# A change to a kernel

A Trainium2 kernel in raw Bass. Each change is traced through the code before it is run; then its result is given, and at the end why.

## The inputs

The reference program's inputs, by name, type and shape:

~~~text
x: float32 [8, 128, 128]
cond_512: float32 [8, 64]
L0_cond_W_dec: float32 [64, 3870]
L0_cond_b_dec: float32 [3870]
L0_cond_V: float32 [30, 128]
L0_ffn_q_w: float32 [128, 128]
L0_ffn_q_b: float32 [128]
L0_ffn_k_w: float32 [128, 64]
L0_ffn_k_b: float32 [64]
L0_ffn_v_w: float32 [128, 64]
L0_ffn_v_b: float32 [64]
L0_ffn_o_w: float32 [128, 128]
L0_ffn_o_b: float32 [128]
L0_ffn_router_w: float32 [128, 8]
L0_ffn_router_b: float32 [8]
L0_ffn_w1: float32 [8, 128, 256]
L0_ffn_b1: float32 [8, 256]
L0_ffn_w2: float32 [8, 256, 128]
L0_ffn_b2: float32 [8, 128]
L1_cond_k_aff_w: float32 [128, 64]
L1_cond_k_aff_b: float32 [128]
L1_cond_k_w: float32 [128, 128]
L1_cond_k_b: float32 [128]
L1_cond_o_aff_w: float32 [128, 64]
L1_cond_o_aff_b: float32 [128]
L1_cond_o_w: float32 [128, 128]
L1_cond_o_b: float32 [128]
L1_ffn_router_w: float32 [8, 128]
L1_ffn_w1: float32 [8, 128, 512]
L1_ffn_w2: float32 [8, 512, 128]
~~~

## The kernel

This version passes the check below. Parts that the changes do not touch are left out, as marked.

~~~python
from contextlib import ExitStack
import concourse.bass as bass
from concourse import mybir
BATCH, SEQ, D = 8, 128, 128
TOK = BATCH * SEQ
HALF = 512
HALVES = TOK // HALF
PER_HALF = HALF // SEQ
COND = 64
RANK = 30
HEADS, KPH = 16, 4
GROUPS = HEADS // 4
E = 8
CHUNKS = (256 // 128, 512 // 128)
H1, D1 = 16, D // 16
NEAR = H1 // 2 + 1
MOE_SCALE = 0.3
DEMOD_EPS = 1e-8
TOP_EPS = 1e-8
F32 = mybir.dt.float32
FR = mybir.dt.float32r
F16 = mybir.dt.float16
ALU = mybir.AluOpType
ACT = mybir.ActivationFunctionType
AX = mybir.AxisListType
def columns(*fields):
    at, found = 0, {}
    for name, width in fields:
        found[name] = (at, at + width)
        at += width
    return found, at
ROWS = 32
COND_AT, COND_W = columns(("cond", ROWS), ("ubias", 128), ("kaff", D), ("oaff", D), ("wdec", ROWS * D))
QKV = 3 * HEADS * KPH
PROJ_AT, PROJ_W = columns(("vt", 128), ("w", QKV), ("bias", QKV), ("one", 1), ("mq", 1), ("mk", 1), ("vrep", 128), ("ident", 128))
CONST_AT, CONST_W = columns(
    ("ident", 128), ("wk", D), ("wk_t", D), ("wo_t", D), ("kb", D), ("ow", D), ("rw0", E), ("rw1", E),
    ("rb", BATCH * E), ("rank", BATCH * E), ("b1", E * CHUNKS[0]), ("ob0", 1), ("ob1", 1))
JOBS = [(layer, e, half) for layer in range(2) for e in range(E) for half in range(HALVES)]
CHUNK_LIST = [(j, fc) for j, (layer, _, _) in enumerate(JOBS) for fc in range(CHUNKS[layer])]
FIRST_CHUNK = {j: c for c, (j, fc) in enumerate(CHUNK_LIST) if fc == 0}
END_CHUNK = {j: c + 1 for c, (j, fc) in enumerate(CHUNK_LIST)}
JOBS_PER_LAYER = E * HALVES
WARM_UP = 14
B2_AFTER = (0, 1)
LAG = 2
def program(nc, cond_pack, proj_pack, x_t, const_pack, sel_pack, w_layer0, w_layer1, out):
    with ExitStack() as ctx:
        def sb(name, shape, dt=F32):
            return ctx.enter_context(nc.sbuf_tensor(name, shape, dt))
        def sem(name):
            return ctx.enter_context(nc.semaphore(name))
        bank = [ctx.enter_context(nc.psum_tensor(f"bank{i}", [128, 512], F32)) for i in range(8)]
        early = sb("early", [128, COND_W])
        condp = early[0:COND + 1, :]
        ao = early[:, 0:TOK]
        projp = sb("projp", [128, PROJ_W])
        g = sb("g", [128, 3, 512])
# ... lines 59 to 63 left out
        def C(name):
            a, b = CONST_AT[name]
            return const[:, a:b]
        def PP(name):
            a, b = PROJ_AT[name]
            return projp[:, a:b]
        def CP(name):
            a, b = COND_AT[name]
            return condp[:, a:b]
        ones_at = sb("ones_at", [128, GROUPS, 32])
        zeros = sb("zeros", [128, 512], F16)
        eps = sb("eps", [128, 1])
        ident16 = sb("ident16", [128, 128], F16)
# ... lines 77 to 90 left out
        negm = sb("negm", [128, 2, GROUPS, 128], F16)
        rz = sb("rz", [128, SEQ])
        newton = sb("newton", [128, SEQ])
        xhs = sb("xhs", [128, TOK])
        mo = sb("mo", [128, TOK])
        mo_hi = sb("mo_hi", [128, TOK], FR)
        mo_lo = sb("mo_lo", [128, TOK], FR)
# ... lines 98 to 106 left out
        parts = sb("parts", [128, BATCH, 2 * E], FR)
        comb_t = sb("comb_t", [16, HALVES, HALF], FR)
        style = sb("style", [128, 2, BATCH])
        style2 = sb("style2", [128, 2, BATCH])
        wsq = sb("wsq", [128, 2, D])
        demod_step = sb("demod_step", [128, 2 * BATCH])
        demod = sb("demod", [128, 2, BATCH])
        wmod = sb("wmod", [128, BATCH, D])
        kx2 = val[:, 0:4, :].rearrange("p a b -> p (a b)").rearrange("p (b c) -> p b c", b=BATCH)
        gram = val[:, 4:6, :].rearrange("p t (s h) -> p t s h", s=H1)
        amat = val[:, 6:8, :].rearrange("p i (t s h) -> p i t s h", t=2, s=H1)
        dots = early[:, 0:2 * NEAR * D]
        att_t = early[:, 2 * NEAR * D:2 * NEAR * D + 2 * SEQ].rearrange("p (i c) -> p i c", i=2)
        diag = g[:, 0:2, :].rearrange("p a b -> p (a b)").rearrange("p (b c) -> p b c", b=BATCH)
        prod = probs[:, :, :, :].rearrange("p i a b -> p i (a b)")
        small = sb("small", [128, 2, 2, 2, H1])
        def view(t, first, dims):
            a = t[:, ...] if not isinstance(t, bass.AP) else t
            return bass.AP(tensor=a.tensor, offset=a.offset + first, ap=[list(a.ap[0]), *[list(x) for x in dims]])
        def u_copy(blk, n):
            return (urep[:, :, blk, :].rearrange("p b (c k) -> p b c k", c=4)[:, :, :, 4 * n:4 * n + 4],
                    view(bank[4 + n], 0, [[1, BATCH], [32, 4], [128, 4]]))
        ld_proj, ld_cond, ld_x, ld_const = sem("ld_proj"), sem("ld_cond"), sem("ld_x"), sem("ld_const")
        ld_w = [sem("ld_w_even"), sem("ld_w_odd")]
        stored = sem("stored")
        zeros_made, consts_made, sel_done = sem("zeros_made"), sem("consts_made"), sem("sel_done")
        wstack_mm, wstack_done = sem("wstack_mm"), sem("wstack_done")
        u_mm, u_rows, u_tr, u_done, u_copied = sem("u_mm"), sem("u_rows"), sem("u_tr"), sem("u_done"), sem("u_copied")
        style_mm, ubias_done, style_done = sem("style_mm"), sem("ubias_done"), sem("style_done")
        demod_mm, demod_log, demod_read, demod_done, diag_done = (
            sem("demod_mm"), sem("demod_log"), sem("demod_read"), sem("demod_done"), sem("diag_done"))
        wmod_mm, wmod_done, wsq_done, val_clear = sem("wmod_mm"), sem("wmod_done"), sem("wsq_done"), sem("val_clear")
        t_mm, t_hi, t_done = sem("t_mm"), sem("t_hi"), sem("t_done")
        proj_mm, k_hi, k_done, v_done, hs_done = sem("proj_mm"), sem("k_hi"), sem("k_done"), sem("v_done"), sem("hs_done")
        q_mm, q_hi, s1_mm, mx_done = sem("q_mm"), sem("q_hi"), sem("s1_mm"), sem("mx_done")
        negm_mm, q_done, s2_mm, exp_done = sem("negm_mm"), sem("q_done"), sem("s2_mm"), sem("exp_done")
        av_mm, log_done, inv_done, ao_done = sem("av_mm"), sem("log_done"), sem("inv_done"), sem("ao_done")
        mo_mm, mo_done, mo_split = sem("mo_mm"), sem("mo_done"), sem("mo_split")
        rt_mm, rt_sub, rt_exp, parts_done = sem("rt_mm"), sem("rt_sub"), sem("rt_exp"), sem("parts_done")
        parts_tr, comb_done, comb_two, b2_mm, acc_init = (
            sem("parts_tr"), sem("comb_done"), sem("comb_two"), sem("b2_mm"), sem("acc_init"))
        w_done, h_mm, gelu_done, hi_done, lo_done, y_mm = (
            sem("w_done"), sem("h_mm"), sem("gelu_done"), sem("hi_done"), sem("lo_done"), sem("y_mm"))
        cb_mm, cb_read, weighted_done, acc_done, x1_done = (
            sem("cb_mm"), sem("cb_read"), sem("weighted_done"), sem("acc_done"), sem("x1_done"))
        kx_dup = sem("kx_dup")
        kx_mm, kx_done, sub_done, soft_exp, a_done, prod_near, prod_far = (
            sem("kx_mm"), sem("kx_done"), sem("sub_done"), sem("soft_exp"), sem("a_done"), sem("prod_near"), sem("prod_far"))
        att_mm, att_read = sem("att_mm"), sem("att_read")
        out_done, mo_tile, mo_tile_read, acc_zero = sem("out_done"), sem("mo_tile"), sem("mo_tile_read"), sem("acc_zero")
        dve_chain, pool_chain = sem("dve_chain"), sem("pool_chain")
        block = ctx.enter_context(nc.Block())
        def weight_slot(k):
            return 512 * (k % 6) if k < E else 1024 * ((k - E + 1) % 3)
        def slot_free(k):
            if k < E:
                return k - 6 if k >= 6 else None
            return {0: 3, 1: 5, 2: 7}.get(k - E, k - 3)
        UNITS = [(kind, half, i) for half in range(HALVES)
                 for kind, n in (("k", GROUPS), ("v", half), ("hs", 1)) for i in range(n)]
        PROJ_BANKS = [3, 4, 5, 6, 7]
        def unit_free(u):
            kind = UNITS[u][0]
            n = sum(1 for x in UNITS[:u + 1] if x[0] == kind)
            return {"k": k_done, "v": v_done, "hs": hs_done}[kind], n
        @block.sync
        def _(sp):
# ... lines 174 to 178 left out
            for k in range(2 * E):
# ... lines 180 to 184 left out
                sp.dma_start(raw[:, k % 2, 0:width], w[:, e, :]).then_inc(ld_w[k % 2], 16)
            for half in range(HALVES):
                sp.wait_ge(out_done, half + 1)
                sp.dma_start(out[:, half * HALF:(half + 1) * HALF],
                             xhs[:, half * HALF:(half + 1) * HALF]).then_inc(stored, 16)
            sp.wait_ge(stored, 16 * HALVES)
        @block.tensor
        def _(pe):
            def mm(dst, lhs, rhs, start=True, stop=True, **kw):
                return nc.tensor.matmul(dst, lhs, rhs, start=start, stop=stop, **kw)
            pe.wait_ge(zeros_made, 1)
            for _ in range(WARM_UP):
                mm(bank[7][:], zeros[:, 0:128], zeros[:])
            pe.wait_ge(ld_cond, 16)
            a = COND_AT["wdec"][0]
# ... lines 200 to 223 left out
            for u, (kind, half, i) in enumerate(UNITS):
# ... lines 225 to 228 left out
                dst = bank[PROJ_BANKS[u % len(PROJ_BANKS)]]
                tokens = slice(half * HALF, (half + 1) * HALF)
                if kind == "k":
                    m = mm(dst[:], wst[:, 1, 128 * i:128 * (i + 1)], ts[:, tokens])
                elif kind == "v":
                    for b in range(BATCH):
                        m = mm(dst[:, 64 * b:64 * (b + 1)], ts[:, SEQ * b:SEQ * (b + 1)], wc[:, 128:192])
                else:
                    m = mm(dst[:], vst[:], ts[:, tokens])
                m.then_inc(proj_mm, 1)
# ... lines 239 to 243 left out
            def queries(b):
                if b >= 2:
                    pe.wait_ge(q_done, b - 1)
                for G in range(GROUPS):
                    m = mm(bank[1 + b % 2][:, 128 * G:128 * (G + 1)], wst[:, 0, 128 * G:128 * (G + 1)],
                           ts[:, SEQ * b:SEQ * (b + 1)], start=G == 0, stop=False, skip_group_check=True)
                m.then_inc(q_mm, 1)
            def first_scores(b, r):
                if b >= 1:
                    pe.wait_ge(exp_done, 4 * (b - 1) + r + 1)
                rows = slice(32 * r, 32 * r + 8)
                for G in range(GROUPS):
                    m = mm(bank[3 + r][:, 128 * G:128 * (G + 1)], hi16[rows, b % 2, 128 * G:128 * (G + 1)],
                           kop[rows, G, SEQ * b:SEQ * (b + 1)], tile_position=(32 * r, 0))
                m.then_inc(s1_mm, 1)
            queries(0)
# ... lines 260 to 264 left out
            def minus_max(b):
                pe.wait_ge(mx_done, 4 * (b + 1))
                for G in range(GROUPS):
                    m = mm(bank[1 + b % 2][:, 128 * G:128 * (G + 1)], negm[:, b % 2, G, :], ident16[:],
                           start=False, stop=G == GROUPS - 1, skip_group_check=True)
                m.then_inc(negm_mm, 1)
            def sums(b, G):
                cols = slice(128 * G, 128 * (G + 1))
                flags = dict(start=G == 0, stop=G == GROUPS - 1, skip_group_check=True)
                for r in range(4):
                    h = 4 * G + r
                    mm(bank[7][32 * r:32 * r + 32, 0:SEQ], val[:, b, 32 * h:32 * h + 32],
                       probs[:, b % 2, r, cols], tile_position=(0, 32 * r), **flags)
                for r in range(4):
                    m = mm(bank[0][32 * r:32 * r + 32, 0:SEQ], ones_at[:, G, :],
                           probs[:, b % 2, r, cols], tile_position=(0, 32 * r), **flags)
                if G == GROUPS - 1:
                    m.then_inc(av_mm, 1)
            def output_projection(half):
                pe.wait_ge(ao_done, PER_HALF * (half + 1))
                pe.wait_ge(ld_const, 32)
                mm(bank[1 + half][:], C("ow"), ao[:, half * HALF:(half + 1) * HALF]).then_inc(mo_mm, 1)
            minus_max(0)
            for b in range(BATCH):
                if b + 1 < BATCH:
                    queries(b + 1)
                pe.wait_ge(q_done, b + 1)
                for r in range(4):
                    rows = slice(32 * r, 32 * r + 32)
                    for G in range(GROUPS):
                        m = mm(bank[3 + r][:, 128 * G:128 * (G + 1)], kop[rows, G, SEQ * b:SEQ * (b + 1)],
                               qop[rows, b % 2, 128 * G:128 * (G + 1)], tile_position=(32 * r, 0))
                    m.then_inc(s2_mm, 1)
                if b + 1 < BATCH:
                    pe.wait_ge(q_hi, b + 2)
                if b + 1 < BATCH:
                    for r in range(4):
                        first_scores(b + 1, r)
                if b >= 1:
                    pe.wait_ge(ao_done, b)
                else:
                    pe.wait_ge(v_done, 1)
                    pe.wait_ge(demod_done, 1)
                pe.wait_ge(exp_done, 4 * (b + 1))
                sums(b, 0)
                sums(b, 1)
                sums(b, 2)
                if b + 1 < BATCH:
                    minus_max(b + 1)
                else:
                    output_projection(0)
                sums(b, 3)
            output_projection(1)
            def route(layer):
                for half in range(HALVES):
                    if layer == 0:
                        pe.wait_ge(mo_done, half + 1)
                    else:
                        pe.wait_ge(mo_tile_read, PER_HALF * (half + 1))
                    if layer == 0 and half == 0:
                        pe.wait_ge(ao_done, BATCH)
                    for t in range(half * PER_HALF, (half + 1) * PER_HALF):
                        m = mm(bank[0][:, E * t:E * (t + 1)], mo[:, SEQ * t:SEQ * (t + 1)], C(f"rw{layer}"))
                m.then_inc(rt_mm, 1)
                if layer == 0:
                    pe.wait_ge(diag_done, 1)
                    for b in range(BATCH):
                        m = mm(bank[5 + b // PER_HALF][:, SEQ * (b % PER_HALF):SEQ * (b % PER_HALF + 1)],
                               C("wk"), diag[:, b, :])
                    m.then_inc(wmod_mm, 1)
                pe.wait_ge(parts_done, layer + 1)
                for half in range(HALVES):
                    for t in range(PER_HALF):
                        m = nc.tensor.transpose(bank[(0, 7)[half]][0:16, 128 * t:128 * (t + 1)],
                                                parts[:, half * PER_HALF + t, :].bitcast(F32), C("ident"))
                    m.then_inc(parts_tr, 1)
            def slots(k, first, count):
                base = weight_slot(k) + 128 * first
                return slice(base, base + 128 * count)
            def first_product(c):
# ... lines 345 to 348 left out
                    if j >= 2:
                        pe.wait_ge(cb_read, j - 1)
                    mm(bank[5 + j % 2][:], sel[:, 128 * e:128 * (e + 1)], comb_t[:, half, :]).then_inc(cb_mm, 1)
                    pe.wait_ge(w_done, k + 1)
                if c >= 3:
                    pe.wait_ge(gelu_done, c - 2)
                tokens = slice(half * HALF, (half + 1) * HALF)
                at = slots(k, fc, 1)
                dst = bank[1 + c % 3][:]
                if layer == 0 and c < 2:
                    pe.wait_ge(mo_done, HALVES)
                mm(dst, w_hi[:, at], mo_hi[:, tokens], stop=False)
                mm(dst, w_hi[:, at], mo_lo[:, tokens], start=False, stop=False)
                mm(dst, w_lo[:, at], mo_hi[:, tokens], start=False).then_inc(h_mm, 1)
            def second_product(c):
                j, fc = CHUNK_LIST[c]
                layer, e, half = JOBS[j]
                k = layer * E + e
                n = CHUNKS[layer]
                if fc == 0 and j >= 2:
                    pe.wait_ge(weighted_done, j - 1)
                pe.wait_ge(lo_done, c + 1)
# ... lines 371 to 375 left out
            def experts(layer):
                first, end = FIRST_CHUNK[layer * JOBS_PER_LAYER], END_CHUNK[(layer + 1) * JOBS_PER_LAYER - 1]
                pe.wait_ge(mo_split, HALVES * (layer + 1))
                pe.wait_ge(comb_done, layer + 1)
                pe.wait_ge(comb_two, layer + 1)
                pe.wait_ge(wmod_done, 1)
                pe.wait_ge(sel_done, 1)
                for c in range(first, end + LAG):
                    if c < end:
                        first_product(c)
                    if c - LAG >= first:
                        second_product(c - LAG)
                    if layer == 0 and c in B2_AFTER:
                        half = B2_AFTER.index(c)
                        if half == 1:
                            pe.wait_ge(acc_init, 1)
                        mm(bank[0][:], selp[:, E * 128:], comb_t[:, half, :].bitcast(F32)).then_inc(b2_mm, 1)
            route(0)
            experts(0)
            for half in range(HALVES):
                pe.wait_ge(x1_done, half + 1)
                if half == 0:
                    pe.wait_ge(wmod_done, 1)
                for b in range(half * PER_HALF, (half + 1) * PER_HALF):
                    m = mm(bank[1 + half][:, SEQ * (b % PER_HALF):SEQ * (b % PER_HALF + 1)],
                           x1[:, SEQ * b:SEQ * (b + 1)], wmod[:, b, :])
                m.then_inc(kx_mm, 1)
            def output(b):
                pe.wait_ge(att_read, b + 1)
                if b >= 2:
                    pe.wait_ge(mo_tile_read, b - 1)
                mm(bank[5 + b % 2][:, 0:SEQ], C("wo_t"), att_t[:, b % 2, :]).then_inc(mo_tile, 1)
            for b in range(BATCH):
                if b >= 2:
                    pe.wait_ge(att_read, b - 1)
                pe.wait_ge(prod_near, b + 1)
                for s in range(H1):
                    if s == NEAR:
                        pe.wait_ge(prod_far, b + 1)
                    m = mm(bank[3 + b % 2][:, 0:128], prod[:, b % 2, 128 * s:128 * (s + 1)], C("ident"),
                           start=s == 0, stop=s == H1 - 1)
                m.then_inc(att_mm, 1)
                if b >= 1:
                    output(b - 1)
            output(BATCH - 1)
            route(1)
            experts(1)
        @block.scalar
        def _(act):
            def activate(dst, src, func, **kw):
                return nc.scalar.activation(dst, src, func, **kw)
            nc.scalar.preload_act_table_set("natural_log_exp_and_others")
            act.wait_ge(u_mm, 2)
            activate(urows[:, 512:1024], bank[2][:], ACT.Copy).then_inc(u_rows, 1)
            act.wait_ge(u_tr, 8)
            for blk in range(4):
                ins = activate(*u_copy(blk, 1), ACT.Copy)
            ins.then_inc(u_copied, 1)
            act.wait_ge(ubias_done, 1)
            for b in range(BATCH):
                if b % PER_HALF == 0:
                    act.wait_ge(t_mm, b // PER_HALF + 1)
                activate(ts[:, SEQ * b:SEQ * (b + 1)],
                         bank[1 + b // PER_HALF][:, SEQ * (b % PER_HALF):SEQ * (b % PER_HALF + 1)],
                         ACT.Identity, bias=ubias[:, b:b + 1]).then_inc(t_hi, 1)
            nk = 0
            for u, (kind, half, i) in enumerate(UNITS):
                src = bank[PROJ_BANKS[u % len(PROJ_BANKS)]][:]
                if kind == "hs":
                    continue
                act.wait_ge(proj_mm, u + 1)
                if kind == "k":
                    if nk >= 2:
                        act.wait_ge(k_done, nk - 1)
                    activate(hi16[:, nk % 2, :], src, ACT.Copy).then_inc(k_hi, 1)
                    nk += 1
                else:
                    act.wait_ge(val_clear, 1)
                    for G in range(GROUPS):
                        ins = activate(view(val[:], (128 + KPH) * G, [[512, BATCH], [32, 4], [1, KPH]]),
                                       view(src, 4 * KPH * G, [[HEADS * KPH, BATCH], [KPH, 4], [1, KPH]]), ACT.Copy)
                    ins.then_inc(v_done, 1)
            def query_parts(b):
                act.wait_ge(q_mm, b + 1)
                if b < 2:
                    act.wait_ge(k_done, GROUPS * HALVES)
                else:
                    act.wait_ge(q_done, b - 1)
                activate(hi16[:, b % 2, :], bank[1 + b % 2][:], ACT.Copy).then_inc(q_hi, 1)
            def inverse_sums(b):
                act.wait_ge(av_mm, b + 1)
                if b >= 1:
                    act.wait_ge(ao_done, b)
                activate(rz[:], bank[0][:, 0:SEQ], ACT.Ln).then_inc(log_done, 1)
                act.wait_ge(log_done, b + 1)
                activate(rz[:], rz[:], ACT.Exp, scale=-1.0).then_inc(inv_done, 1)
            query_parts(0)
            act.wait_ge(demod_mm, 1)
            flat = demod[:].rearrange("p w b -> p (w b)")
            activate(flat, bank[0][:, 32:48], ACT.Ln, bias=eps[:]).then_inc(demod_log, 1)
            act.wait_ge(demod_log, 1)
            activate(flat, flat, ACT.Exp, scale=-0.5).then_inc(demod_read, 1)
            for b in range(BATCH):
                if b + 1 < BATCH:
# ... lines 480 to 482 left out
                for r in range(4):
                    act.wait_ge(s2_mm, 4 * b + r + 1)
                    if b >= 2 and r == 0:
                        act.wait_ge(av_mm, b - 1)
                    activate(probs[:, b % 2, r, :], bank[3 + r][:], ACT.Exp,
                             scale=float(KPH) ** -0.5).then_inc(exp_done, 1)
            inverse_sums(BATCH - 1)
            def soft(q):
                act.wait_ge(sub_done, q + 1)
                pair = amat[:, q % 2, :, :, :].rearrange("p t s h -> p (t s h)")
                activate(pair, pair, ACT.Exp, scale=float(D1) ** -0.5).then_inc(soft_exp, 1)
            def block_output(b):
                act.wait_ge(mo_tile, b + 1)
                activate(mo[:, SEQ * b:SEQ * (b + 1)], bank[5 + b % 2][:, 0:SEQ],
                         ACT.Identity, scale=demod[:, 1, b:b + 1], bias=C("ob1")).then_inc(mo_tile_read, 1)
            def routing(layer):
                act.wait_ge(rt_sub, layer + 1)
                activate(rt[:, 1, :, :], rt[:, 0, :, :], ACT.Exp).then_inc(rt_exp, 1)
            def second_weights(layer):
                act.wait_ge(parts_tr, HALVES * (layer + 1))
                activate(comb_t[:, 1, :], bank[7][0:16, :], ACT.Copy).then_inc(comb_two, 1)
            def experts(layer):
                for c in range(FIRST_CHUNK[layer * JOBS_PER_LAYER], END_CHUNK[(layer + 1) * JOBS_PER_LAYER - 1]):
                    j, fc = CHUNK_LIST[c]
                    _, e, half = JOBS[j]
                    act.wait_ge(h_mm, c + 1)
                    if c >= 3:
                        act.wait_ge(lo_done, c - 2)
                    if layer == 0:
                        a = CONST_AT["b1"][0] + CHUNKS[0] * e + fc
                        activate(g[:, c % 3, :], bank[1 + c % 3][:], ACT.Gelu, bias=const[:, a:a + 1]).then_inc(gelu_done, 1)
                    else:
                        activate(g[:, c % 3, :], bank[1 + c % 3][:], ACT.Gelu).then_inc(gelu_done, 1)
                    act.wait_ge(gelu_done, c + 1)
                    if c >= 3:
                        act.wait_ge(y_mm, c - 2)
                    activate(g_hi[:, c % 3, :], g[:, c % 3, :], ACT.Copy).then_inc(hi_done, 1)
                    if fc == 0:
                        act.wait_ge(cb_mm, j + 1)
                        if j >= 2:
                            act.wait_ge(weighted_done, j - 1)
                        activate(cbs[:, j % 2, :], bank[5 + j % 2][:], ACT.Copy).then_inc(cb_read, 1)
                    if layer == 0 and c in B2_AFTER:
                        half = B2_AFTER.index(c)
                        act.wait_ge(b2_mm, half + 1)
                        activate(acc[:, half * HALF:(half + 1) * HALF], bank[0][:], ACT.Copy).then_inc(acc_init, 1)
            for half in range(HALVES):
                act.wait_ge(mo_mm, half + 1)
                activate(mo[:, half * HALF:(half + 1) * HALF], bank[1 + half][:], ACT.Identity,
                         bias=C("ob0")).then_inc(mo_done, 1)
            routing(0)
            act.wait_ge(wmod_mm, 1)
            for b in range(BATCH):
                ins = activate(wmod[:, b, :], bank[5 + b // PER_HALF][:, SEQ * (b % PER_HALF):SEQ * (b % PER_HALF + 1)],
                               ACT.Copy, scale=style[:, 0, b:b + 1])
            ins.then_inc(wmod_done, 1)
            second_weights(0)
            experts(0)
            for half in range(HALVES):
                act.wait_ge(kx_done, half + 1)
                rows = kx2[:, half * PER_HALF:(half + 1) * PER_HALF, :]
                activate(rows[:, :, 128:256], rows[:, :, 0:128], ACT.Copy).then_inc(kx_dup, 1)
                if half == 0:
                    soft(0)
            for b in range(BATCH):
                if b % 2 == 0 and b + 2 < BATCH:
                    soft(b // 2 + 1)
                act.wait_ge(att_mm, b + 1)
                if b >= 2:
                    act.wait_ge(mo_tile, b - 1)
                activate(att_t[:, b % 2, :], bank[3 + b % 2][:, 0:128], ACT.Copy,
                         scale=style[:, 1, b:b + 1]).then_inc(att_read, 1)
                if b >= 1:
                    block_output(b - 1)
            block_output(BATCH - 1)
            routing(1)
            second_weights(1)
            experts(1)
        @block.vector
        def _(dve):
            v = nc.vector
            linked = [0]
            def link(ins):
                ins.then_inc(dve_chain, 1)
                linked[0] += 1
                dve.wait_ge(dve_chain, linked[0])
            v.memset(zeros[:], 0.0).then_inc(zeros_made, 1)
            v.memset(negm[:], 0.0)
            v.memset(eps[:], DEMOD_EPS)
# ... lines 572 to 579 left out
            dve.wait_ge(wstack_mm, 1)
            link(v.tensor_tensor(wfull[:], bank[3][:, 0:QKV], PP("bias"), ALU.add))
            v.tensor_copy(ident16[:], PP("ident")).then_inc(consts_made, 1)
            dve.wait_ge(u_tr, 8)
# ... lines 584 to 600 left out
            for b in range(BATCH):
                dve.wait_ge(t_hi, PER_HALF * (b // PER_HALF + 1))
                cols = slice(SEQ * b, SEQ * (b + 1))
                ins = v.scalar_tensor_tensor(
                    ts[64:128, cols], bank[1 + b // PER_HALF][64:128, SEQ * (b % PER_HALF):SEQ * (b % PER_HALF + 1)],
                    ubias[64:128, b:b + 1], ts[64:128, cols].bitcast(F32), ALU.add, ALU.subtract)
                if b % PER_HALF == PER_HALF - 1:
                    ins.then_inc(t_done, 1)
            nk = 0
            for u, (kind, half, i) in enumerate(UNITS):
                src = bank[PROJ_BANKS[u % len(PROJ_BANKS)]][:]
                tokens = slice(half * HALF, (half + 1) * HALF)
                if kind == "k":
                    nk += 1
                    dve.wait_ge(k_hi, nk)
                    v.scalar_tensor_tensor(kop[:, i, tokens], hi16[:, (nk - 1) % 2, :], PP("mk"), src,
                                           ALU.mult, ALU.add).then_inc(k_done, 1)
                elif kind == "hs":
                    dve.wait_ge(proj_mm, u + 1)
                    v.tensor_tensor(xhs[:, tokens], src, xT[:, tokens], ALU.add).then_inc(hs_done, 1)
            def normalise(b):
                dve.wait_ge(inv_done, b + 1)
                link(v.tensor_tensor(newton[:], bank[0][:, 0:SEQ], rz[:], ALU.mult))
                link(v.scalar_tensor_tensor(newton[:], newton[:], 2.0, rz[:], ALU.subtract, ALU.mult))
                v.scalar_tensor_tensor(ao[:, SEQ * b:SEQ * (b + 1)], bank[7][:, 0:SEQ], -1.0, newton[:],
                                       ALU.mult, ALU.mult).then_inc(ao_done, 1)
            def split_output(layer, half):
                tokens = slice(half * HALF, (half + 1) * HALF)
                if layer == 0:
                    dve.wait_ge(mo_done, half + 1)
                else:
                    dve.wait_ge(mo_tile_read, PER_HALF * (half + 1))
                link(v.tensor_copy(mo_hi[:, tokens], mo[:, tokens]))
                v.tensor_tensor(mo_lo[:, tokens], mo[:, tokens], mo_hi[:, tokens].bitcast(F32),
                                ALU.subtract).then_inc(mo_split, 1)
            def demodulation():
                flat = demod[:].rearrange("p w b -> p (w b)")
                dve.wait_ge(demod_read, 1)
                link(v.tensor_tensor(demod_step[:], flat, flat, ALU.mult))
                link(v.scalar_tensor_tensor(demod_step[:], bank[0][:, 32:48], DEMOD_EPS, demod_step[:], ALU.add, ALU.mult))
                link(v.tensor_scalar(demod_step[:], demod_step[:], -0.5, 1.5, ALU.mult, ALU.add))
                v.tensor_tensor(flat, flat, demod_step[:], ALU.mult).then_inc(demod_done, 1)
                dve.wait_ge(demod_done, 1)
                for b in range(BATCH):
                    ins = v.tensor_scalar(diag[:, b, :], PP("ident"), demod[:, 0, b:b + 1], None, ALU.mult)
                ins.then_inc(diag_done, 1)
            for b in range(BATCH):
                for r in range(4):
                    dve.wait_ge(s1_mm, 4 * b + r + 1)
                    if b >= 2 and r == 0:
                        dve.wait_ge(negm_mm, b - 1)
                    v.tensor_reduce(negm[:, b % 2, :, 32 * r + 16:32 * r + 17],
# ... lines 653 to 661 left out
                    normalise(b - 1)
            dve.wait_ge(ld_const, 32)
            v.tensor_copy(sel[:], selp[:, 0:E * 128]).then_inc(sel_done, 1)
            split_output(0, 0)
            normalise(BATCH - 1)
            def routing(layer):
                wide = [128, BATCH, E]
                logits, p, one, key, two, rest = (rt[:, i, :, :] for i in (2, 1, 3, 4, 5, 6))
                top, inv, most, second, total = (rs[:, i, :, :] for i in (0, 1, 2, 3, 4))
                src = bank[0][:, 0:BATCH * E].rearrange("p (t e) -> p t e", t=BATCH)
                rank = C("rank").rearrange("p (t e) -> p t e", t=BATCH)
                def pick(dst, values, largest):
                    link(v.tensor_tensor(key, values, largest.to_broadcast(wide), ALU.is_equal))
                    link(v.tensor_tensor(key, key, rank, ALU.mult))
                    link(v.tensor_reduce(most, key, AX.X, ALU.max))
                    link(v.tensor_tensor(dst, key, most.to_broadcast(wide), ALU.is_equal))
                dve.wait_ge(rt_mm, layer + 1)
                if layer == 0:
                    link(v.tensor_tensor(logits, src, C("rb").rearrange("p (t e) -> p t e", t=BATCH), ALU.add))
                else:
                    link(v.tensor_copy(logits, src))
                link(v.tensor_reduce(top, logits, AX.X, ALU.max))
                v.tensor_tensor(rt[:, 0, :, :], logits, top.to_broadcast(wide), ALU.subtract).then_inc(rt_sub, 1)
                split_output(layer, 1)
                dve.wait_ge(rt_exp, layer + 1)
                link(v.tensor_reduce(total, p, AX.X, ALU.add))
                link(v.tensor_reduce(top, p, AX.X, ALU.max))
                pick(one, p, top)
                link(v.scalar_tensor_tensor(rest, one, -2.0, p, ALU.mult, ALU.add))
                link(v.tensor_reduce(second, rest, AX.X, ALU.max))
                pick(two, rest, second)
                link(v.tensor_tensor(one, one, two, ALU.add))
                v.tensor_tensor(one, one, p, ALU.mult)
                link(v.tensor_tensor(inv, top, second, ALU.add))
                if layer == 0:
                    link(v.scalar_tensor_tensor(inv, total, TOP_EPS, inv, ALU.mult, ALU.add))
                link(v.reciprocal(inv, inv))
                link(v.tensor_tensor(one, one, inv.to_broadcast(wide), ALU.mult))
                link(v.tensor_copy(parts[:, :, 0:E], one))
                v.tensor_tensor(parts[:, :, E:2 * E], one, parts[:, :, 0:E].bitcast(F32),
                                ALU.subtract).then_inc(parts_done, 1)
                dve.wait_ge(parts_tr, layer * HALVES + 1)
                v.tensor_copy(comb_t[:, 0, :], bank[0][0:16, :]).then_inc(comb_done, 1)
            def weigh(j):
                dve.wait_ge(y_mm, END_CHUNK[j])
                dve.wait_ge(cb_read, j + 1)
                if j >= 2:
                    dve.wait_ge(acc_done, j - 1)
                v.tensor_tensor(weighted[:, j % 2, :], bank[(4, 7)[j % 2]][:], cbs[:, j % 2, :],
                                ALU.mult).then_inc(weighted_done, 1)
            def experts(layer):
                first, end = FIRST_CHUNK[layer * JOBS_PER_LAYER], END_CHUNK[(layer + 1) * JOBS_PER_LAYER - 1]
                for c in range(first, end + LAG):
                    if c < end:
                        dve.wait_ge(hi_done, c + 1)
                        if c >= 3:
                            dve.wait_ge(y_mm, c - 2)
                        v.tensor_tensor(g_lo[:, c % 3, :], g[:, c % 3, :], g_hi[:, c % 3, :].bitcast(F32),
                                        ALU.subtract).then_inc(lo_done, 1)
                    d = c - LAG
                    if first <= d and END_CHUNK[CHUNK_LIST[d][0]] == d + 1:
                        weigh(CHUNK_LIST[d][0])
            routing(0)
# ... lines 725 to 730 left out
            def keys(half):
                dve.wait_ge(kx_mm, half + 1)
                v.tensor_tensor(kx2[:, half * PER_HALF:(half + 1) * PER_HALF, 0:128],
                                bank[1 + half][:].rearrange("p (t c) -> p t c", t=PER_HALF),
                                view(C("kb"), 0, [[0, PER_HALF], [1, 128]]), ALU.add).then_inc(kx_done, 1)
            def scores(q):
                i = q % 2
# ... lines 738 to 779 left out
            for half in range(HALVES):
                tokens = slice(half * HALF, (half + 1) * HALF)
                dve.wait_ge(acc_done, 2 * JOBS_PER_LAYER)
                v.tensor_tensor(xhs[:, tokens], acc[:, tokens], x1[:, tokens], ALU.add).then_inc(out_done, 1)
        @block.gpsimd
        def _(pool):
            p = nc.gpsimd
            p.memset(val[:], 0.0).then_inc(val_clear, 1)
            def split_weights(k):
                if k >= 2 * E:
                    return
                width = 2 * CHUNKS[k // E] * 128
                pool.wait_ge(ld_w[k % 2], 16 * (k // 2 + 1))
                if slot_free(k) is not None:
                    pool.wait_ge(y_mm, END_CHUNK[slot_free(k) * HALVES + HALVES - 1])
                at = slice(weight_slot(k), weight_slot(k) + width)
                p.tensor_copy(w_hi[:, at], raw[:, k % 2, 0:width]).then_inc(pool_chain, 1)
                pool.wait_ge(pool_chain, k + 1)
                p.tensor_tensor(w_lo[:, at], raw[:, k % 2, 0:width], w_hi[:, at].bitcast(F32),
                                ALU.subtract).then_inc(w_done, 1)
            def accumulate(j):
                half = JOBS[j][2]
                tokens = slice(half * HALF, (half + 1) * HALF)
                pool.wait_ge(weighted_done, j + 1)
                if j >= 1:
                    pool.wait_ge(acc_done, j)
                p.tensor_tensor(acc[:, tokens], acc[:, tokens], weighted[:, j % 2, :], ALU.add).then_inc(acc_done, 1)
            def layer_of_experts(layer):
                for e in range(E):
                    k = layer * E + e
                    if layer == 0 and e in (1, 2, 4, 6):
                        split_weights({1: 6, 2: 7, 4: 8, 6: 9}[e])
                    elif layer == 1:
                        split_weights(k + 2)
                    for half in range(HALVES):
                        accumulate(k * HALVES + half)
            for k in range(6):
                split_weights(k)
                if k == 0:
                    pool.wait_ge(ld_const, 32)
                    for w, name in enumerate(("wk_t", "wo_t")):
                        p.tensor_tensor(wsq[:, w, :], C(name), C(name), ALU.mult).then_inc(wsq_done, 1)
            pool.wait_ge(acc_init, HALVES)
            layer_of_experts(0)
            pool.wait_ge(x1_done, HALVES)
            p.memset(acc[:], 0.0).then_inc(acc_zero, 1)
            for b in range(BATCH):
                i = b % 2
# ... lines 828 to 830 left out
                p.tensor_tensor(prod[:, i, NEAR * 128:].rearrange("p (s h d) -> p s h d", s=H1 - NEAR, h=H1),
                                view(amat[:, b // 2 % 2, b % 2, :, :], H1 * NEAR, [[H1, H1 - NEAR], [1, H1], [0, D1]]),
                                view(kx2[:, b, :], D1 * (H1 - 1), [[-D1, H1 - NEAR], [D1, H1], [1, D1]]),
                                ALU.mult).then_inc(prod_far, 1)
            pool.wait_ge(acc_zero, 1)
            layer_of_experts(1)
def kernel(**inputs):
# ... lines 838 to 854 left out
    V = t["L0_cond_V"]
# ... lines 856 to 858 left out
    def first_columns(q):
        return q.reshape(-1, HEADS, 2 * KPH)[:, :, :KPH].reshape(-1, HEADS * KPH)
    w_qkv = np.concatenate([first_columns(t["L0_ffn_q_w"]), t["L0_ffn_k_w"], t["L0_ffn_v_w"]], 1)
    bias = np.zeros((4, 32, QKV), f32)
# ... lines 863 to 869 left out
    ow = np.zeros((4, 32, D), f32)
# ... lines 871 to 874 left out
    rank = np.tile(np.arange(E, 0, -1).astype(f32), (128, BATCH))
    const_pack = np.concatenate([
        np.eye(128, dtype=f32), t["L1_cond_k_w"], t["L1_cond_k_w"].T, t["L1_cond_o_w"].T,
        np.tile(t["L1_cond_k_b"], (128, 1)), ow.reshape(128, D),
        t["L0_ffn_router_w"], t["L1_ffn_router_w"].T, np.tile(t["L0_ffn_router_b"], (128, BATCH)), rank,
# ... lines 880 to 883 left out
    sel_pack = np.concatenate([sel.reshape(16, E * 128), np.tile(t["L0_ffn_b2"], (2, 1))], 1)
    def expert_weights(w1, w2, chunks):
        return np.concatenate([w1.transpose(1, 0, 2), w2.reshape(E, chunks, 128, D).transpose(2, 0, 1, 3)
                               .reshape(128, E, chunks * D)], 2)
# ... lines 888 to 895 left out
    for name, a in arrays.items():
        a = np.ascontiguousarray(a)
        feed[f"in_{name}"] = a
        args.append(nc.dram_tensor(f"in_{name}", a.shape, mybir.dt.from_np(a.dtype), kind="ExternalInput").ap())
    args.append(nc.dram_tensor("out_t", (D, TOK), F32, kind="ExternalOutput").ap())
# ... lines 901 to 904 left out
~~~

## The check

Each version is built for the chip and then run in the instruction-level simulator with its race detector on. The run must end, and the outputs must be finite and agree with the reference within bounds. A version can fail by a data race, a semaphore race, a deadlock, NaN or inf, wrong values, a read of memory that it has not written, or a refusal by the build. The simulator fills memory that was never written with NaN and refuses most reads of bytes that still belong to an earlier tile.

## Change 1, to the kernel above

~~~diff
--- before.py
+++ after.py
@@ -42,7 +42,9 @@
 END_CHUNK = {j: c + 1 for c, (j, fc) in enumerate(CHUNK_LIST)}
 JOBS_PER_LAYER = E * HALVES
 WARM_UP = 14
-B2_AFTER = (0, 1)
+B2_AFTER = (4, 6)
+ROUTING_FILL = 12
+LOGIT_BANK = (3, 7)
 LAG = 2
 def program(nc, cond_pack, proj_pack, x_t, const_pack, sel_pack, w_layer0, w_layer1, out):
     with ExitStack() as ctx:
@@ -153,7 +155,7 @@
         kx_mm, kx_done, sub_done, soft_exp, a_done, prod_near, prod_far = (
             sem("kx_mm"), sem("kx_done"), sem("sub_done"), sem("soft_exp"), sem("a_done"), sem("prod_near"), sem("prod_far"))
         att_mm, att_read = sem("att_mm"), sem("att_read")
-        out_done, mo_tile, mo_tile_read, acc_zero = sem("out_done"), sem("mo_tile"), sem("mo_tile_read"), sem("acc_zero")
+        out_done, acc_zero = sem("out_done"), sem("acc_zero")
         dve_chain, pool_chain = sem("dve_chain"), sem("pool_chain")
         block = ctx.enter_context(nc.Block())
         def weight_slot(k):
@@ -280,10 +282,15 @@
                            probs[:, b % 2, r, cols], tile_position=(0, 32 * r), **flags)
                 if G == GROUPS - 1:
                     m.then_inc(av_mm, 1)
-            def output_projection(half):
-                pe.wait_ge(ao_done, PER_HALF * (half + 1))
+            def output_projection(b):
+                pe.wait_ge(ao_done, b + 1)
                 pe.wait_ge(ld_const, 32)
-                mm(bank[1 + half][:], C("ow"), ao[:, half * HALF:(half + 1) * HALF]).then_inc(mo_mm, 1)
+                mm(bank[0][:, SEQ:2 * SEQ], C("ow"), ao[:, SEQ * b:SEQ * (b + 1)]).then_inc(mo_mm, 1)
+            def logits(layer, t):
+                pe.wait_ge(mo_done, layer * BATCH + t + 1)
+                m = mm(bank[LOGIT_BANK[layer]][:, E * t:E * (t + 1)], mo[:, SEQ * t:SEQ * (t + 1)], C(f"rw{layer}"))
+                if t == BATCH - 1:
+                    m.then_inc(rt_mm, 1)
             minus_max(0)
             for b in range(BATCH):
                 if b + 1 < BATCH:
@@ -302,36 +309,34 @@
                         first_scores(b + 1, r)
                 if b >= 1:
                     pe.wait_ge(ao_done, b)
+                    if b >= 2:
+                        pe.wait_ge(mo_done, b - 1)
                 else:
                     pe.wait_ge(v_done, 1)
                     pe.wait_ge(demod_done, 1)
+                if b >= 1:
+                    output_projection(b - 1)
                 pe.wait_ge(exp_done, 4 * (b + 1))
                 sums(b, 0)
                 sums(b, 1)
                 sums(b, 2)
                 if b + 1 < BATCH:
                     minus_max(b + 1)
-                else:
-                    output_projection(0)
                 sums(b, 3)
-            output_projection(1)
+            for t in range(BATCH - 1):
+                logits(0, t)
+            output_projection(BATCH - 1)
+            logits(0, BATCH - 1)
             def route(layer):
-                for half in range(HALVES):
-                    if layer == 0:
-                        pe.wait_ge(mo_done, half + 1)
-                    else:
-                        pe.wait_ge(mo_tile_read, PER_HALF * (half + 1))
-                    if layer == 0 and half == 0:
-                        pe.wait_ge(ao_done, BATCH)
-                    for t in range(half * PER_HALF, (half + 1) * PER_HALF):
-                        m = mm(bank[0][:, E * t:E * (t + 1)], mo[:, SEQ * t:SEQ * (t + 1)], C(f"rw{layer}"))
-                m.then_inc(rt_mm, 1)
                 if layer == 0:
                     pe.wait_ge(diag_done, 1)
                     for b in range(BATCH):
                         m = mm(bank[5 + b // PER_HALF][:, SEQ * (b % PER_HALF):SEQ * (b % PER_HALF + 1)],
                                C("wk"), diag[:, b, :])
                     m.then_inc(wmod_mm, 1)
+                pe.wait_ge(rt_exp, layer + 1)
+                for _ in range(ROUTING_FILL):
+                    mm(bank[4][:], zeros[:, 0:128], zeros[:])
                 pe.wait_ge(parts_done, layer + 1)
                 for half in range(HALVES):
                     for t in range(PER_HALF):
@@ -355,8 +360,6 @@
                 tokens = slice(half * HALF, (half + 1) * HALF)
                 at = slots(k, fc, 1)
                 dst = bank[1 + c % 3][:]
-                if layer == 0 and c < 2:
-                    pe.wait_ge(mo_done, HALVES)
                 mm(dst, w_hi[:, at], mo_hi[:, tokens], stop=False)
                 mm(dst, w_hi[:, at], mo_lo[:, tokens], start=False, stop=False)
                 mm(dst, w_lo[:, at], mo_hi[:, tokens], start=False).then_inc(h_mm, 1)
@@ -403,8 +406,8 @@
             def output(b):
                 pe.wait_ge(att_read, b + 1)
                 if b >= 2:
-                    pe.wait_ge(mo_tile_read, b - 1)
-                mm(bank[5 + b % 2][:, 0:SEQ], C("wo_t"), att_t[:, b % 2, :]).then_inc(mo_tile, 1)
+                    pe.wait_ge(mo_done, BATCH + b - 1)
+                mm(bank[5 + b % 2][:, 0:SEQ], C("wo_t"), att_t[:, b % 2, :]).then_inc(mo_mm, 1)
             for b in range(BATCH):
                 if b >= 2:
                     pe.wait_ge(att_read, b - 1)
@@ -417,7 +420,11 @@
                 m.then_inc(att_mm, 1)
                 if b >= 1:
                     output(b - 1)
+                if b >= 2:
+                    logits(1, b - 2)
             output(BATCH - 1)
+            logits(1, BATCH - 2)
+            logits(1, BATCH - 1)
             route(1)
             experts(1)
         @block.scalar
@@ -462,9 +469,13 @@
                 else:
                     act.wait_ge(q_done, b - 1)
                 activate(hi16[:, b % 2, :], bank[1 + b % 2][:], ACT.Copy).then_inc(q_hi, 1)
+            def first_output(b):
+                act.wait_ge(mo_mm, b + 1)
+                activate(mo[:, SEQ * b:SEQ * (b + 1)], bank[0][:, SEQ:2 * SEQ], ACT.Identity, bias=C("ob0")).then_inc(mo_done, 1)
             def inverse_sums(b):
                 act.wait_ge(av_mm, b + 1)
                 if b >= 1:
+                    first_output(b - 1)
                     act.wait_ge(ao_done, b)
                 activate(rz[:], bank[0][:, 0:SEQ], ACT.Ln).then_inc(log_done, 1)
                 act.wait_ge(log_done, b + 1)
@@ -492,9 +503,9 @@
                 pair = amat[:, q % 2, :, :, :].rearrange("p t s h -> p (t s h)")
                 activate(pair, pair, ACT.Exp, scale=float(D1) ** -0.5).then_inc(soft_exp, 1)
             def block_output(b):
-                act.wait_ge(mo_tile, b + 1)
+                act.wait_ge(mo_mm, BATCH + b + 1)
                 activate(mo[:, SEQ * b:SEQ * (b + 1)], bank[5 + b % 2][:, 0:SEQ],
-                         ACT.Identity, scale=demod[:, 1, b:b + 1], bias=C("ob1")).then_inc(mo_tile_read, 1)
+                         ACT.Identity, scale=demod[:, 1, b:b + 1], bias=C("ob1")).then_inc(mo_done, 1)
             def routing(layer):
                 act.wait_ge(rt_sub, layer + 1)
                 activate(rt[:, 1, :, :], rt[:, 0, :, :], ACT.Exp).then_inc(rt_exp, 1)
@@ -526,16 +537,14 @@
                         half = B2_AFTER.index(c)
                         act.wait_ge(b2_mm, half + 1)
                         activate(acc[:, half * HALF:(half + 1) * HALF], bank[0][:], ACT.Copy).then_inc(acc_init, 1)
-            for half in range(HALVES):
-                act.wait_ge(mo_mm, half + 1)
-                activate(mo[:, half * HALF:(half + 1) * HALF], bank[1 + half][:], ACT.Identity,
-                         bias=C("ob0")).then_inc(mo_done, 1)
+            first_output(BATCH - 1)
             routing(0)
             act.wait_ge(wmod_mm, 1)
             for b in range(BATCH):
                 ins = activate(wmod[:, b, :], bank[5 + b // PER_HALF][:, SEQ * (b % PER_HALF):SEQ * (b % PER_HALF + 1)],
                                ACT.Copy, scale=style[:, 0, b:b + 1])
             ins.then_inc(wmod_done, 1)
+            nc.scalar.preload_act_table_set("gelu_and_others")
             second_weights(0)
             experts(0)
             for half in range(HALVES):
@@ -549,13 +558,14 @@
                     soft(b // 2 + 1)
                 act.wait_ge(att_mm, b + 1)
                 if b >= 2:
-                    act.wait_ge(mo_tile, b - 1)
+                    act.wait_ge(mo_mm, BATCH + b - 1)
                 activate(att_t[:, b % 2, :], bank[3 + b % 2][:, 0:128], ACT.Copy,
                          scale=style[:, 1, b:b + 1]).then_inc(att_read, 1)
                 if b >= 1:
                     block_output(b - 1)
             block_output(BATCH - 1)
             routing(1)
+            nc.scalar.preload_act_table_set("gelu_and_others")
             second_weights(1)
             experts(1)
         @block.vector
@@ -626,10 +636,7 @@
                                        ALU.mult, ALU.mult).then_inc(ao_done, 1)
             def split_output(layer, half):
                 tokens = slice(half * HALF, (half + 1) * HALF)
-                if layer == 0:
-                    dve.wait_ge(mo_done, half + 1)
-                else:
-                    dve.wait_ge(mo_tile_read, PER_HALF * (half + 1))
+                dve.wait_ge(mo_done, layer * BATCH + PER_HALF * (half + 1))
                 link(v.tensor_copy(mo_hi[:, tokens], mo[:, tokens]))
                 v.tensor_tensor(mo_lo[:, tokens], mo[:, tokens], mo_hi[:, tokens].bitcast(F32),
                                 ALU.subtract).then_inc(mo_split, 1)
@@ -668,7 +675,7 @@
                 wide = [128, BATCH, E]
                 logits, p, one, key, two, rest = (rt[:, i, :, :] for i in (2, 1, 3, 4, 5, 6))
                 top, inv, most, second, total = (rs[:, i, :, :] for i in (0, 1, 2, 3, 4))
-                src = bank[0][:, 0:BATCH * E].rearrange("p (t e) -> p t e", t=BATCH)
+                src = bank[LOGIT_BANK[layer]][:, 0:BATCH * E].rearrange("p (t e) -> p t e", t=BATCH)
                 rank = C("rank").rearrange("p (t e) -> p t e", t=BATCH)
                 def pick(dst, values, largest):
                     link(v.tensor_tensor(key, values, largest.to_broadcast(wide), ALU.is_equal))
~~~

### Trace

1. The diff, in order.
   - `B2_AFTER` becomes (4, 6). `ROUTING_FILL = 12` and `LOGIT_BANK = (3, 7)` are new.
   - Semaphores `mo_tile` and `mo_tile_read` go; `mo_mm` and `mo_done` serve both layers.
   - PE `output_projection(b)` works per batch into `bank[0][:, 128:256]`. New `logits(layer, t)` writes bank 3 or 7.
   - PE attention loop: new `mo_done` wait, and `output_projection(b - 1)` before `sums`.
   - `route`: logits and waits removed, a `rt_exp` wait and 12 matmuls into bank 4 added.
   - `first_product`: the `mo_done` wait goes. `output(b)` changes semaphores. `logits(1, ..)` moves into the second attention loop.
   - ACT: `first_output` inside `inverse_sums`, new counts, two table preloads.
   - DVE: new count in `split_output`; `src` comes from the new bank.

2. Counts. `mo_mm` is incremented only by PE: 8 times by `output_projection`, then 8 by `output`. `mo_done` is incremented only by ACT: 8 by `first_output`, 8 by `block_output`. The thresholds `layer * BATCH + t + 1`, `BATCH + b - 1` and `layer * BATCH + PER_HALF * (half + 1)` give 1..8, 9..16, and 4, 8, 12, 16. Each semaphore has a single in-order incrementer, so no wait can be met by a foreign increment.

3. Does the projection in bank 0 collide with the readers of bank 0? At b=1 PE waits `ao_done` 1, so `normalise(0)` has read bank 0, and that followed both ACT activations of `inverse_sums(0)`. The projection then writes columns 128:256, and `sums(1, ..)` follows on PE. ACT reads those columns only in `inverse_sums(1)`, after `act.wait_ge(av_mm, 2)`, when all of `sums(1)` has finished. In between, PE does not touch bank 0 until b=2, where it waits `ao_done` 2 and `mo_done` 1. Middle trip b=4: `ao_done` 4, `mo_done` 3, so `first_output(2)` has read the columns before `output_projection(3)` overwrites them. Bank 0 is never shared in time between PE and a reader.

4. The last trip: after `sums(7, 3)`, `logits(0, 6)` waits `mo_done` 7, which is `first_output(6)` inside `inverse_sums(7)`. Then `output_projection(7)` waits `ao_done` 8, and `first_output(7)` waits `mo_mm` 8. Ordered.

5. Do the start flags destroy anything in bank 0? The projection has start=True and clears the bank's written-bits; at that moment `sums(b - 1)` is complete and read. Then `sums(b, 0)` starts with `start=G == 0`, which clears bits again. By the Trainium skill's PSUM page `first_mm` clears bits, not data, so the projection in columns 128:256 stays readable. No projection falls between G=0 and G=3 any more; the old call there, in the else branch beside `minus_max`, is gone. The numbers survive.

6. Can the new waits in the first loop form a cycle? PE at b waits `mo_done` b-1, from `first_output(b - 2)`, which precedes the Ln of `inverse_sums(b - 1)`. `ao_done` b already depends on that Ln. `first_output(b - 2)` needs `mo_mm` b-1, issued before `sums(b - 1)`, which ACT has already awaited through `av_mm` b. The call site of `inverse_sums` on ACT is left out, but these dependencies hold wherever it stands in the unchanged loop. DVE's `split_output(0, 0)` needs `mo_done` 4, from `inverse_sums(4)`, so it cannot block `normalise(7)`.

7. Is `C("ob0")` loaded when ACT reads it? `mo_mm` follows PE's `ld_const` 32. That wait is no new obstacle at b=1: `demod_done` at b=0 depends on Pool's `wsq`, made after `ld_const` 32, if the unprinted demodulation matmuls use it; in any case the load needs nothing from this loop that the printed lines show.

8. Logits, layer 0, bank 3. Its last users are the r=0 scores of b=7, read by ACT's Exp; PE waited `exp_done` 32 before `sums(7, 0)`. The eight writes take disjoint 8-column ranges, each complete on its own. DVE reads after `rt_mm` 1. The next PE writer of bank 3 is `first_product(2)` (`1 + c % 3`), after `parts_done` 1, which follows DVE's read.

9. Logits, layer 1, bank 7. The previous users are odd jobs of layer 0; job 15 is read by `weigh(15)`, and accumulation of it must precede x1, for which PE waits `x1_done` 2 (the x1 lines are left out). The second attention uses banks 1 to 6 only, so nothing else enters bank 7. The transposes into bank 7 wait `parts_done` 2, after the logits copy.

10. Does `logits(1, b - 2)` stall PE against ACT? At b=2 it waits `mo_done` 9, `block_output(0)`, run in ACT's trip 1 right after `att_read` 2. `output(1)` just before already waited `att_read` 2, and `mo_mm` 9 came from PE trip 1. At b=7 it waits 14, by the same path. After the loop, 15 and 16 follow `output(6)` and `output(7)`. `att_t` slots: ACT at b waits `mo_mm` 8+b-1, so `output(b - 2)` has consumed the slot.

11. Filler matmuls in bank 4. At layer 0 the bank was last read by Exp (r=1), covered by `exp_done` 32. At layer 1 it was last read by ACT for b=7, and `output(7)` waited `att_read` 8. The operands are the F16 zeros of the warm-up. `rt_exp` depends on `rt_mm` and ACT, both already issued. `wmod` goes to banks 5 and 6, also covered by `exp_done`, and `diag_done` stays.

12. Removed waits. In `route(0)`, `ao_done` 8 now sits in `output_projection(7)` and `mo_done` 8 in `logits(0, 7)`; they protect bank 7 and bank 0 before the transposes. In `first_product`, banks 1 and 2 no longer carry the projection; their queries were released by `q_done` 8, awaited in the loop. `mo_hi` and `mo_lo` still have `mo_split`.

13. `B2_AFTER` at (4, 6): Pool accumulates only after `acc_init` 2, and `weigh(2)` waits `acc_done` 1. Is there a cycle? `weigh(2)` runs in DVE trip c=7 (END_CHUNK[2] = 6). ACT finishes its second init at c=6, needing `h_mm` 7, `lo_done` 4, `y_mm` 4, `cb_mm` 4, `weighted_done` 2 and `b2_mm` 2. `weigh(1)` runs at DVE c=5 and needs no `acc_done`. PE at c=6 needs `gelu_done` 4, `cb_read` 2, then `second_product(4)` with `weighted_done` 1 and `lo_done` 5, then `acc_init` 1 from ACT c=4. ACT c=4 needs `b2_mm` 1, from the end of PE trip 4. None of these depends on `acc_done`, and `w_done` up to 6 precedes Pool's wait. The slack suffices by one DVE trip. Parts of `first_product` and `second_product` are left out; the printed waits suffice for this.

14. Bank 0 for the b2 matmul: DVE's `comb_done` read is awaited before, and the second product waits `acc_init` 1. Clean.

15. Table preloads: `gelu_and_others` is a shipped set name. Copy belongs to every set by the Trainium skill's ScalarE page, so `second_weights` is served. The Exp of `soft` after `experts(0)` needs a switch back, which the skill says the back end places before an activation that needs one.

16. Weighing up: no fault was met. The riskiest new access is the projection in bank 0 beside `sums`, closed by `act.wait_ge(av_mm, b + 1)` before `first_output(b - 1)` and by `pe.wait_ge(mo_done, b - 1)` with `ao_done` on PE. Next is the later `B2_AFTER`, closed by `weigh(2)` falling after c=6. The forecast is a pass.

Verdict before the run: it passes the check (chance of passing: 88 in 100).

### Result

The version passed the check.

## Why change 1 passed

A near version produced NaN or inf:

~~~text
NonfiniteError: dt.float32@bank0_set:[[512, 128], [1, 128]]_acted has 14336 nonfinite elements, 87.5%
~~~

From that version to this one:

~~~diff
--- before.py
+++ after.py
@@ -315,4 +315,6 @@
                     pe.wait_ge(v_done, 1)
                     pe.wait_ge(demod_done, 1)
+                if b >= 1:
+                    output_projection(b - 1)
                 pe.wait_ge(exp_done, 4 * (b + 1))
                 sums(b, 0)
@@ -321,6 +323,4 @@
                 if b + 1 < BATCH:
                     minus_max(b + 1)
-                if b >= 1:
-                    output_projection(b - 1)
                 sums(b, 3)
             for t in range(BATCH - 1):
~~~

The weak place is bank 0, which now holds two things: the softmax sums in columns 0:128, accumulated over four `sums` calls, and the projection in `bank[0][:, SEQ:2 * SEQ]`. The projection is a `start=True` matmul. The Trainium skill's PSUM page states the rule: `first_mm` clears the written-bits of the whole bank on the quadrants written, and a later matmul without it overwrites where a bit is clear.

What keeps this right is the position of `output_projection(b - 1)`: ahead of `sums(b, 0)`, whose `start=G == 0` opens the group anew, and behind `pe.wait_ge(ao_done, b)`, so the previous sums have been read. No data is erased, so the projection survives for `first_output`.

The near version called it after `minus_max`, between `sums(b, 2)` and `sums(b, 3)`. The bits were cleared in mid-group, so G=3 replaced the total of G=0 to 2. The message fits: 14336 is 87.5% of 128 x 128, which leaves 2048 finite elements, 16 partitions of 128 columns. That matches the G=3 rows, four per quadrant, the others being zero, if the G=3 slice of `ones_at` fills the same four columns as `val` does (its fill is left out). The sixteen columns per block that `val` leaves zero must then be filled by an earlier group, or the passing version too would take the log of zero. The nonfinite operation is likely the `ACT.Ln` of `bank[0][:, 0:SEQ]`, taking the log of zero.

The trace in hindsight. Step 2 misstates two ranges: `layer * BATCH + t + 1` runs over 1..16 and `BATCH + b - 1`, used from b=2, over 9..14; its conclusion about the increments holds. Step 5 decided it: it asked whether the projection's start flag harms bank 0 and closed it with the call standing before `sums(b, 0)`, naming the gap between G=0 and G=3 that the near version used. Step 3 supplied the matching order against the readers. Step 11 is incomplete: `rt_exp` also depends on DVE through `rt_sub`, which the printed `routing` increments without needing the filler. Steps 6, 7, 9 and 13 leaned on left-out lines (the `inverse_sums` call site, the demodulation matmuls, x1, `first_product` and `second_product`); the pass settles, for the simulator, that no deadlock or race came of them. Step 15's table switch on a chip is not run.

To carry over. When a matmul with `start=True` is moved into a PSUM bank that also holds an open accumulation, check that it falls before the group's own start or after its last matmul: disjoint columns do not protect the group, because the clear covers the whole bank on the quadrants written.
